# A change to a kernel

A Trainium2 kernel in Tile for eight cores. Each change is traced through the code before it is run; then its result is given, and at the end why.

## The inputs

From the reference program:

~~~python
kernel_name = 'mk_decoder_preln_d1_seqx_r4_62aa09'
~~~

The reference program's inputs, by name, type and shape, before any split over the cores:

~~~text
x: bfloat16 [16, 256, 512]
ctx_2048: bfloat16 [16, 256, 512]
L0_attn_w_down_q: bfloat16 [384, 512]
L0_attn_b_down_q: bfloat16 [384]
L0_attn_w_up_q: bfloat16 [512, 384]
L0_attn_b_up_q: bfloat16 [512]
L0_attn_w_down_kv: bfloat16 [128, 512]
L0_attn_b_down_kv: bfloat16 [128]
L0_attn_w_up_k: bfloat16 [512, 128]
L0_attn_b_up_k: bfloat16 [512]
L0_attn_w_up_v: bfloat16 [512, 128]
L0_attn_b_up_v: bfloat16 [512]
L0_attn_wq_r: bfloat16 [512, 384]
L0_attn_bq_r: bfloat16 [512]
L0_attn_wk_r: bfloat16 [512, 128]
L0_attn_bk_r: bfloat16 [512]
L0_attn_wo: bfloat16 [512, 512]
L0_attn_bo: bfloat16 [512]
L0_xattn_ssm_kernel: bfloat16 [32, 512]
L0_xattn_D: bfloat16 [32]
L0_ffn_router_w: bfloat16 [512, 16]
L0_ffn_gate_w: bfloat16 [16, 512, 192]
L0_ffn_up_w: bfloat16 [16, 512, 192]
L0_ffn_down_w: bfloat16 [16, 192, 512]
~~~

## The kernel

This version passes the check below.

~~~python
import numpy as np
from contextlib import ExitStack
import concourse.bass as bass
import concourse.tile as tile
from concourse import mybir
from concourse.libnrt import PhysicalAddress, logical_to_physical_core_id
from concourse.replica_groups import get_dma_mask_from_physical
F32 = mybir.dt.float32
F32R = mybir.dt.float32r
BF = mybir.dt.bfloat16
I32 = mybir.dt.int32
U32 = mybir.dt.uint32
AF = mybir.ActivationFunctionType
ALU = mybir.AluOpType
AX = mybir.AxisListType
P = 128
D = 512
NT = 4
NE = 16
FF = 192
SL = 64
def input_shard_spec():
    b = ("core_a", "core_b", "hbm")
    return {"x": (b, None, None), "ctx_2048": (b, None, None)}
def _rope_tables():
    exps = np.arange(0, 4, 2, dtype=np.float64)
    tn = (1.0 / (10000.0**exps / 512.0)).astype(np.float32)
    ang = np.outer(np.arange(256, dtype=np.float32), tn).astype(np.float32).astype(np.float64)
    cos, sin = np.cos(ang), np.sin(ang)
    tab = np.zeros((64, 256), np.float32)
    for f in range(4):
        i = f // 2
        tab[f] = cos[:, i] - 1.0
        tab[32 + f] = (-sin[:, i]) if f % 2 == 0 else sin[:, i]
    return tab
def kernel(tc, ins, outs):
    import ml_dtypes
    nc = tc.nc
    out = outs[0]
    PE, V, A, G, S = nc.tensor, nc.vector, nc.scalar, nc.gpsimd, nc.sync
    eye = np.eye(P, dtype=np.float32)
    sel = np.zeros((P, P), np.float32)
    psel = np.zeros((P, P), np.float32)
    for c in range(4):
        sel[c, c] = 1.0
        sel[32 + c, c] = 1.0
        psel[c, c] = 1.0
        psel[c ^ 1, 32 + c] = 1.0
    upper = np.triu(np.ones((P, P), np.float32), 1)
    s4 = np.zeros((P, 4), np.float32)
    for j in range(4):
        for g in range(4):
            s4[32 * j + g, g] = 1.0
    iota16 = np.tile(np.arange(NE, dtype=np.float32), (P, 1))
    slot = np.tile(np.repeat(np.arange(SL, dtype=np.float32) - 256.0, 4), (P, 1))
    cst = np.concatenate([eye, psel, sel, upper, s4, iota16, slot], axis=1)
    NC = cst.shape[1]
    cdram = nc.inline_tensor(np.ascontiguousarray(cst.astype(ml_dtypes.bfloat16)), name="consts")
    rdram = nc.inline_tensor(_rope_tables(), name="ropetab")
    kscr = nc.dram_tensor("kscr", [32, 640], BF)
    es = ExitStack()
    pc = es.enter_context(tc.tile_pool(name="pc", bufs=1))
    pw = es.enter_context(tc.tile_pool(name="pw", bufs=2))
    ar = es.enter_context(tc.tile_pool(name="arena", bufs=1))
    ph = {"es": None}
    def phase(nb, no=0):
        if ph["es"] is not None:
            ph["es"].close()
        e_ = ph["es"] = ExitStack()
        n = ph["n"] = ph.get("n", 0) + 1
        def pool(kind, bufs):
            return e_.enter_context(
                tc.tile_pool(name=f"{kind}{n}", bufs=bufs, space=bass.MemoryType.PSUM, reuse_waits="tile")
            )
        ph["pp"] = pool("pp", nb)
        if no:
            ph["o"] = pool("po", no)
    def bank(dt=F32, shape=(P, 512)):
        return ph["pp"].tile(list(shape), dt, name="bank", tag="bank")
    def obank():
        return ph["o"].tile([P, 512], F32, name="ob", tag="ob")
    phase(8)
    R1, R2, R3 = 0, 74 * 1024, 120 * 1024
    cur = {}
    def at(region, shape, dt, name, off=None, bufs=1):
        n = int(np.prod(shape[1:])) * mybir.dt.size(dt)
        if off is not None:
            cur[region] = off
        o = cur.get(region, 0)
        cur[region] = o + -(-n // 32) * 32 * bufs
        return ar.tile(list(shape), dt, name=name, tag=name, offset=region + o, bufs=bufs)
    A.preload_act_table_set("natural_log_exp_and_others")
    xb = pc.tile([P, NT, D], BF, name="xb")
    xv = ins["x"][:, :, :].rearrange("b (s p) d -> p (b s) d", p=P)
    S.dma_start(xb[:, 0:2, :], xv[:, 0:2, :])
    C = pc.tile([P, NC], BF, name="C")
    A.dma_start(C[:], cdram[:, :])
    S.dma_start(xb[:, 2:4, :], xv[:, 2:4, :])
    eyeB, pselB, selB, upB = C[:, 0:128], C[:, 128:256], C[:, 256:384], C[:, 384:512]
    W = {}
    def load_nat(name, rows, cols, region=R1):
        t = at(region, (P, rows // P, cols), BF, "n_" + name)
        S.dma_start(t[:], ins["L0_attn_" + name][:, :].rearrange("(r p) c -> p r c", p=P))
        W[name] = t
    load_nat("w_down_q", 384, 512)
    load_nat("w_down_kv", 128, 512)
    kn = at(R1, (32, 640), BF, "kn")
    G.memset(kn[:], 0.0)
    S.dma_start(kn[:, 127:639], ins["L0_xattn_ssm_kernel"][:, :])
    dn = pc.tile([32, 1], BF, name="dn")
    S.dma_start(dn[:], ins["L0_xattn_D"][:].rearrange("(p o) -> p o", o=1))
    cx = at(R1, (P, NT, D), BF, "cx")
    S.dma_start(cx[:], ins["ctx_2048"][:, :, :].rearrange("b (s p) d -> p (b s) d", p=P))
    bT = at(R1, (24, P), BF, "bT")
    r0 = 0
    for name, n in (("b_down_q", 3), ("b_down_kv", 1), ("b_up_q", 4), ("bq_r", 4), ("b_up_k", 4), ("bk_r", 4), ("b_up_v", 4)):
        S.dma_start(bT[r0 : r0 + n, :], ins["L0_attn_" + name][:].rearrange("(r p) -> r p", p=P))
        r0 += n
    load_nat("w_up_k", 512, 128)
    load_nat("wk_r", 512, 128)
    load_nat("w_up_q", 512, 384)
    load_nat("wq_r", 512, 384)
    tab = at(R1, (64, 256), F32, "tab")
    S.dma_start(tab[:], rdram[:, :])
    brow = at(R1, (1, D), BF, "brow")
    S.dma_start(brow[:], ins["L0_attn_bo"][:].rearrange("(o d) -> o d", o=1))
    load_nat("w_up_v", 512, 128)
    rwB = pc.tile([P, 4, NE], BF, name="rwB")
    S.dma_start(rwB[:], ins["L0_ffn_router_w"][:, :].rearrange("(k p) e -> p k e", p=P))
    load_nat("wo", 512, 512)
    epsT = pc.tile([P, 1], F32, name="epsT")
    V.memset(epsT[:], 1e-5)
    oneB = pc.tile([P, P], BF, name="oneB")
    V.memset(oneB[:], 1.0)
    eyeF = pc.tile([P, P], F32, name="eyeF")
    V.tensor_copy(eyeF[:], eyeB)
    io16 = pc.tile([P, NE], F32, name="io16")
    G.tensor_copy(io16[:], C[:, 516 : 516 + NE])
    slots = C[:, 516 + NE : 516 + NE + 4 * SL]
    selR = at(R1, (P, P), F32R, "selR")
    G.tensor_copy(selR[:], selB)
    seltR = at(R2, (P, 4, P), F32R, "seltR")
    for g in range(4):
        G.tensor_copy(seltR[:, g, :], C[:, 512 + g : 513 + g].to_broadcast([P, P]))
    rw = pc.tile([P, 4, NE], F32R, name="rw")
    G.tensor_copy(rw[:], rwB[:])
    nhalf = pc.tile([P, 1], F32, name="nhalf")
    V.memset(nhalf[:], -0.5)
    def ln_stats(src, pool=False):
        st = pw.tile([P, 6], F32, name="st", tag="st", bufs=4)
        V.bn_stats(st[:], src)
        mv = pw.tile([P, 2], F32, name="mv", tag="mv", bufs=4)
        V.bn_aggr(mv[:], st[:])
        rs = pw.tile([P, 2], F32, name="rs", tag="rs", bufs=4)
        if pool:
            G.tensor_scalar(rs[:, 1:2], mv[:, 1:2], 1e-5, None, op0=ALU.add)
            G.tensor_tensor(rs[:, 0:1], rs[:, 1:2], nhalf[:], op=ALU.pow)
            return mv[:, 0:1], rs[:, 0:1]
        A.activation(rs[:, 1:2], mv[:, 1:2], AF.Ln, bias=epsT[:, 0:1])
        A.activation(rs[:, 0:1], rs[:, 1:2], AF.Exp, scale=-0.5)
        return mv[:, 0:1], rs[:, 0:1]
    xnT = at(R1, (P, 4, 512), F32R, "xnT")
    mvs = pc.tile([P, NT, 2], F32, name="mvs")
    rss = pc.tile([P, 2, NT], F32, name="rss")
    for t0 in range(0, NT, 2):
        for t in range(t0, t0 + 2):
            st = pw.tile([P, 6], F32, name="st", tag="st", bufs=4)
            V.bn_stats(st[:], xb[:, t, :])
            V.bn_aggr(mvs[:, t, :], st[:])
        A.activation(rss[:, 1, t0 : t0 + 2], mvs[:, t0 : t0 + 2, 1], AF.Ln, bias=epsT[:, 0:1])
        A.activation(rss[:, 0, t0 : t0 + 2], rss[:, 1, t0 : t0 + 2], AF.Exp, scale=-0.5)
    for t in range(NT):
        mean, rstd = mvs[:, t, 0:1], rss[:, 0, t : t + 1]
        xn = at(R1, (P, D), F32, "xn", bufs=2) if t == 0 else ar.tile([P, D], F32, name="xn", tag="xn", bufs=2, offset=xn_off)
        if t == 0:
            xn_off = R1 + cur[R1] - 2 * 2048
        V.tensor_scalar(xn[:], xb[:, t, :], mean, rstd, op0=ALU.subtract, op1=ALU.mult)
        tp = bank()
        for k in range(4):
            PE.transpose(tp[:, 128 * k : 128 * k + 128], xn[:, 128 * k : 128 * k + 128], eyeF[:])
        A.copy(xnT[:, :, 128 * t : 128 * t + 128], tp[:].rearrange("p (k c) -> p k c", k=4))
    evi = [0]
    def evac(dst, src):
        evi[0] += 1
        if evi[0] % 2:
            V.tensor_copy(dst, src)
        else:
            A.copy(dst, src)
    def wtrans(names, cblks, rblks, dt, name, region=R1):
        T = at(region, (P, cblks, rblks * P), dt, name)
        for cb in range(cblks):
            b_ = bank()
            for r in range(rblks):
                for i, n in enumerate(names):
                    PE.matmul(
                        b_[:, P * r : P * r + P],
                        lhsT=W[n][:, r, P * cb : P * cb + P],
                        rhs=eyeB,
                        start=(i == 0),
                        stop=(i == len(names) - 1),
                    )
            evac(T[:, cb, :], b_[:, : rblks * P])
        return T
    def wrope(n, cblks, name):
        T = at(R1, (P, cblks, P), F32R, name)
        b_ = bank()
        for cb in range(cblks):
            PE.matmul(b_[:, P * cb : P * cb + P], lhsT=W[n][:, 0, P * cb : P * cb + P], rhs=pselB, start=True, stop=True)
        evac(T[:].rearrange("p a b -> p (a b)"), b_[:, : cblks * P])
        return T
    WdqT = wtrans(["w_down_q"], 4, 3, F32R, "WdqT")
    WdkvT = wtrans(["w_down_kv"], 4, 1, F32R, "WdkvT")
    bP = pc.tile([P, 24], F32, name="bP")
    b_ = bank()
    PE.matmul(b_[:, 0:24], lhsT=bT[:], rhs=C[0:24, 0:24], start=True, stop=True)
    V.tensor_copy(bP[:], b_[:, 0:24])
    bdq, bdkv = bP[:, 0:3], bP[:, 3:4]
    bq = pc.tile([P, 4], F32, name="bq")
    V.tensor_add(bq[:], bP[:, 4:8], bP[:, 8:12])
    bk = pc.tile([P, 4], F32, name="bk")
    V.tensor_add(bk[:], bP[:, 12:16], bP[:, 16:20])
    brB = pc.tile([P, 2], BF, name="brB")
    V.tensor_copy(brB[:, 0:1], bP[:, 8:9])
    V.tensor_copy(brB[:, 1:2], bP[:, 16:17])
    b_ = bank()
    PE.matmul(b_[:, 0:2], lhsT=pselB, rhs=brB[:], start=True, stop=True)
    rb = pc.tile([P, 2], F32, name="rb")
    V.tensor_copy(rb[:], b_[:, 0:2])
    V.tensor_add(kn[:, 127:128], kn[:, 127:128], dn[:])
    S.dma_start(kscr[:, :], kn[:])
    y = at(R3, (P, 4, 32, 2, 40), BF, "y")
    cw = at(R3, (P, 4, 32, 2, 12), BF, "cw")
    cr_off = cur[R1]
    cur[R1] += 2048
    for t in range(NT):
        b, hh = t // 2, t % 2
        cr = ar.tile([P, D], BF, name="cr", tag="cr", bufs=2, offset=R1 + cr_off)
        G.tensor_copy(cr[:], cx[:, t, ::-1])
        tb = bank(BF, (P, 4, 16, 8))
        for k in range(4):
            PE.transpose(
                tb[:, k, :, :].rearrange("p a b -> p (a b)"), cr[:, P * (3 - k) : P * (3 - k) + P], eyeB
            )
        A.copy(cw[:, :, 16 * hh : 16 * hh + 16, b, 0:8], tb[:])
        A.copy(cw[:, :, 16 * hh : 16 * hh + 16, b, 8:12], tb[:, :, :, 0:4])
    Toff = cur[R3]
    cur[R3] += 3 * 4096
    kvoff = cur[R3]
    cur[R3] += 3 * 5120
    conv_state = {}
    def conv_load(hq):
        T = ar.tile([P, 4, 512], BF, name="T", tag="T", bufs=3, offset=R3 + Toff)
        S.dma_start(T[:], bass.AP(kscr, 640 * 4 * hq, [[1, P], [640, 4], [1, 512]]))
        conv_state[("T", hq)] = T
    def conv_kv(ho, eng):
        kv = ar.tile([P, 4, 8, 2, 5, 8], BF, name="kv", tag="kv", bufs=3, offset=R3 + kvoff)
        c8 = cw[:, :, 8 * ho : 8 * ho + 8, :, :].rearrange("p m h b i -> p m (h b) i")
        for d in range(5):
            eng.tensor_mul(
                kv[:, :, :, :, d, :].rearrange("p m h b i -> p m (h b) i"), c8[:, :, :, 0:8], c8[:, :, :, d : d + 8]
            )
        conv_state[("kv", ho)] = kv
    def conv_head(h, use_act):
        T, kv = conv_state[("T", h // 4)], conv_state[("kv", h // 8)]
        b_ = bank(F32, (P, 4, 80))
        for d in range(4):
            PE.matmul(
                b_[:, d:4, :],
                lhsT=T[:, h % 4, P * d : P * d + P],
                rhs=kv[:, 0 : 4 - d, h % 8, :, :, :].rearrange("p m b d i -> p m (b d i)"),
                start=(d == 0),
                stop=(d == 3),
                skip_group_check=True,
            )
        dst = y[:, :, h, :, :].rearrange("p l b c -> p l (b c)")
        if use_act:
            A.copy(dst, b_[:])
        else:
            V.tensor_copy(dst, b_[:])
    ckT = at(R1, (P, 512), F32R, "ckT")
    b_ = bank()
    for k in range(4):
        PE.matmul(b_[:], lhsT=WdkvT[:, k, :], rhs=xnT[:, k, :], start=(k == 0), stop=(k == 3))
    A.activation(ckT[:], b_[:], AF.Identity, bias=bdkv[:, 0:1])
    cqT = at(R1, (P, 3, 512), F32R, "cqT")
    for m in range(3):
        b_ = bank()
        for k in range(4):
            PE.matmul(b_[:], lhsT=WdqT[:, k, P * m : P * m + P], rhs=xnT[:, k, :], start=(k == 0), stop=(k == 3))
        A.activation(cqT[:, m, :], b_[:], AF.Identity, bias=bdq[:, m : m + 1])
    for hq in range(3):
        conv_load(hq)
    conv_kv(0, V)
    conv_kv(1, G)
    WkT = wtrans(["w_up_k", "wk_r"], 1, 4, F32R, "WkT")
    WrkT = wrope("wk_r", 1, "WrkT")
    WqT = wtrans(["w_up_q", "wq_r"], 3, 4, F32R, "WqT")
    WrqT = wrope("wq_r", 3, "WrqT")
    WvT = wtrans(["w_up_v"], 1, 4, F32R, "WvT")
    rt = ar.tile([64, 2, 512], F32R, name="rt", tag="rt", offset=xn_off)
    def up(WT, WrT, src, nk, bias, rbc, ri, name):
        T = at(R2, (P, 4, 512), F32R, name)
        ab = bank()
        for k in range(nk):
            PE.matmul(ab[:], lhsT=WrT[:, k, :], rhs=src(k), start=(k == 0), stop=(k == nk - 1))
        for b in range(2):
            V.scalar_tensor_tensor(
                rt[:, ri, 256 * b : 256 * b + 256],
                ab[0:64, 256 * b : 256 * b + 256],
                rbc[0:64, :],
                tab[:],
                op0=ALU.add,
                op1=ALU.mult,
            )
        for g in (1, 2, 3, 0):
            b_ = bank()
            for k in range(nk):
                PE.matmul(
                    b_[:],
                    lhsT=WT[:, k, P * g : P * g + P],
                    rhs=src(k),
                    start=(k == 0),
                    stop=(k == nk - 1 and g > 0),
                )
            if g == 0:
                PE.matmul(b_[:], lhsT=selR[0:64, :], rhs=rt[:, ri, :], start=False, stop=True)
            A.activation(T[:, g, :], b_[:], AF.Identity, bias=bias[:, g : g + 1])
        return T
    kT = up(WkT, WrkT, lambda k: ckT[:], 1, bk, rb[:, 1:2], 0, "kT")
    qT = up(WqT, WrqT, lambda k: cqT[:, k, :], 3, bq, rb[:, 0:1], 1, "qT")
    vS = at(R2, (P, NT, D), BF, "vS")
    att_off = cur[R2]
    for t in range(NT):
        b_ = bank()
        PE.matmul(b_[:], lhsT=ckT[:, P * t : P * t + P], rhs=WvT[:, 0, :], start=True, stop=True)
        evac(vS[:, t, :], b_[:])
    cur[R2] = 38 * 1024
    woT = wtrans(["wo"], 4, 4, BF, "woT", region=R2)
    bvB = pc.tile([P, 4], BF, name="bvB")
    V.tensor_copy(bvB[:], bP[:, 20:24])
    b_ = bank()
    for g in range(4):
        PE.matmul(b_[0:1, :], lhsT=bvB[:, g : g + 1], rhs=woT[:, g, :], start=(g == 0), stop=(g == 3))
    crow = pc.tile([1, D], F32R, name="crow")
    V.tensor_add(crow[:], b_[0:1, :], brow[:])
    oneR = pc.tile([1, P], F32R, name="oneR")
    V.tensor_copy(oneR[:], oneB[0:1, :])
    x1 = pc.tile([P, NT, D], F32R, name="x1")
    eyeR = pc.tile([P, P], F32R, name="eyeR")
    G.tensor_copy(eyeR[:], eyeB)
    aT = at(R2, (P, 4, 512), BF, "aT")
    cur[R2] = att_off
    scale = 1.0 / np.sqrt(32.0)
    mx = at(R2, (P, 2, 2, P), F32, "mx")
    V.memset(mx[:], 0.0)
    nm = at(R2, (P, 512), F32R, "nm")
    pToff = R2 + cur[R2]
    cur[R2] += 3 * 4096
    def att_scores(b, g):
        sb = [bank() for j in range(4)]
        for qh in range(2):
            for j in range(4):
                PE.matmul(
                    sb[j][:, 256 * qh : 256 * qh + 256],
                    lhsT=qT[32 * j : 32 * j + 32, g, 256 * b + P * qh : 256 * b + P * qh + P],
                    rhs=kT[32 * j : 32 * j + 32, g, 256 * b : 256 * b + 256],
                    start=True,
                    stop=True,
                )
        for j in range(4):
            V.reduce_max(
                mx[:, b, :, 32 * j + g],
                sb[j][:].rearrange("p (q k) -> p q k", q=2),
                axis=AX.X,
            )
    def att_max(b):
        b_ = bank()
        for qh in range(2):
            PE.transpose(b_[:, P * qh : P * qh + P], mx[:, b, qh, :], eyeF[:])
        A.mul(nm[:, 256 * b : 256 * b + 256], b_[:, :256], -1.0)
    def att_exp(b, g):
        pT = ar.tile([P, 4, 2, 256], BF, name="pT", tag="pT", bufs=3, offset=pToff)
        sb = [bank() for j in range(4)]
        for kb in range(2):
            for j in range(4):
                PE.matmul(
                    sb[j][:, 256 * kb : 256 * kb + 256],
                    lhsT=kT[32 * j : 32 * j + 32, g, 256 * b + P * kb : 256 * b + P * kb + P],
                    rhs=qT[32 * j : 32 * j + 32, g, 256 * b : 256 * b + 256],
                    start=True,
                    stop=False,
                )
            for j in range(4):
                PE.matmul(
                    sb[j][:, 256 * kb : 256 * kb + 256],
                    lhsT=seltR[32 * j : 32 * j + 32, g, :],
                    rhs=nm[32 * j : 32 * j + 32, 256 * b : 256 * b + 256],
                    start=False,
                    stop=True,
                )
        for j in range(4):
            A.activation(
                pT[:, j, :, :].rearrange("p k q -> p (k q)"), sb[j][:], AF.Exp, scale=float(scale)
            )
        return pT
    def att_pv(b, g, pT):
        o_ = bank()
        for den in range(2):
            for kb in range(2):
                for j in range(4):
                    h = 4 * g + j
                    PE.matmul(
                        o_[32 * j : 32 * j + 32, 256 * den : 256 * den + 256],
                        lhsT=oneB[:, 0:32] if den else vS[:, 2 * b + kb, 32 * h : 32 * h + 32],
                        rhs=pT[:, j, kb, :],
                        start=(kb == 0),
                        stop=(kb == 1),
                    )
        rc = pw.tile([P, 256], F32, name="rc", tag="rc")
        A.activation(rc[:], o_[:, 256:512], AF.Ln)
        A.activation(rc[:], rc[:], AF.Exp, scale=-1.0)
        V.tensor_mul(aT[:, g, 256 * b : 256 * b + 256], o_[:, 0:256], rc[:])
    qw = pc.tile([P, 4, NT, 16, 12], BF, name="qw")
    st8 = {}
    def ln_apply(dst, src, mean, rstd):
        nb = pw.tile([P, 1], F32, name="nb", tag="nb", bufs=4)
        G.tensor_scalar(nb[:], mean, rstd, -1.0, op0=ALU.mult, op1=ALU.mult)
        A.activation(dst, src, AF.Identity, bias=nb[:, 0:1], scale=rstd)
    def stA(t):
        b_ = bank()
        for g in range(4):
            PE.matmul(b_[:], lhsT=aT[:, g, P * t : P * t + P], rhs=woT[:, g, :], start=(g == 0), stop=False)
        PE.matmul(b_[:], lhsT=oneR[:], rhs=crow[:], start=False, stop=False)
        PE.matmul(b_[:], lhsT=eyeB, rhs=xb[:, t, :], start=False, stop=True)
        mean, rstd = ln_stats(b_[:], t >= 2)
        A.copy(x1[:, t, :], b_[:])
        qx = pw.tile([P, D], BF, name="qx", tag="qx")
        if t < 2:
            V.tensor_scalar(qx[:], b_[:], mean, rstd, op0=ALU.subtract, op1=ALU.mult)
        else:
            ln_apply(qx[:], b_[:], mean, rstd)
        st8[t] = qx
    def stB(t):
        qx = st8[t]
        tb = bank(BF, (P, 4, 16, 8))
        for k in range(4):
            PE.transpose(tb[:, k, :, :].rearrange("p a b -> p (a b)"), qx[:, P * k : P * k + P], eyeB)
        A.copy(qw[:, :, t, :, 0:8], tb[:])
        A.copy(qw[:, :, t, :, 8:12], tb[:, :, :, 0:4])
    x2 = x1[:].bitcast(F32)
    def stC(t):
        b, hh = t // 2, t % 2
        hs = slice(16 * hh, 16 * hh + 16)
        pr = ar.tile([P, 8, 4, 16, 8], BF, name="pr", tag="pr", bufs=2, offset=R1 + 49152)
        yy = y[:, :, hs, b, :].rearrange("p l h (d i) -> p d l h i", d=5)
        q_ = qw[:, :, t, :, :]
        for d in range(5):
            V.tensor_mul(pr[:, d, :, :, :], yy[:, d], q_[:, :, :, d : d + 8])
        for d in range(1, 4):
            V.tensor_mul(pr[:, 4 + d, :, :, d:8], yy[:, d, :, :, 0 : 8 - d], q_[:, :, :, 0 : 8 - d])
            V.tensor_mul(pr[:, 4 + d, :, :, 0:d], yy[:, d, :, :, 8 - d : 8], q_[:, :, :, 8 - d : 8])
        st8[t] = pr
    def stD(t):
        pr = st8[t]
        b_ = st8[t] = bank()
        for i in range(8):
            for lb in range(4):
                PE.matmul(
                    b_[:, P * lb : P * lb + P],
                    lhsT=pr[:, i, lb, :, :].rearrange("p h i -> p (h i)"),
                    rhs=eyeB,
                    start=(i == 0 and lb == 0),
                    stop=False,
                    skip_group_check=True,
                )
        PE.matmul(b_[:], lhsT=eyeR[:], rhs=x1[:, t, :], start=False, stop=True, skip_group_check=True)
    masks = pc.tile([P, NT, NE], BF, name="masks")
    fT_ = {}
    fB, pms, wsel, selT, selW = {}, {}, {}, {}, {}
    def stE(t):
        b_ = st8[t]
        mean, rstd = ln_stats(b_[:], True)
        A.copy(x2[:, t, :], b_[:])
        f = ar.tile([P, D], F32, name="f", tag="f", bufs=2, offset=R3 + Toff)
        ln_apply(f[:], b_[:], mean, rstd)
        fB[t] = pc.tile([P, D], BF, name=f"fB{t}")
        G.tensor_copy(fB[t][:], f[:])
        st8[t] = f
    def stF(t):
        f = st8[t]
        tp = bank()
        for k in range(4):
            PE.transpose(tp[:, P * k : P * k + P], f[:, P * k : P * k + P], eyeF[:])
        fT = ar.tile([P, 4, P], F32R, name="fT", tag="fT", bufs=2, offset=R3 + Toff + 4096)
        A.copy(fT[:], tp[:].rearrange("p (k c) -> p k c", k=4))
        fT_[t] = fT
        lg = bank(F32, (P, NE))
        for k in range(4):
            PE.matmul(lg[:], lhsT=fT[:, k, :], rhs=rw[:, k, :], start=(k == 0), stop=(k == 3))
        L = lg
        m8 = pw.tile([P, 8], F32, name="m8", tag="m8")
        i8 = pw.tile([P, 8], U32, name="i8", tag="i8")
        V.max(m8[:], L[:])
        V.max_index(i8[:], m8[:], L[:])
        i2 = pw.tile([P, 2], F32, name="i2", tag="i2")
        V.tensor_copy(i2[:], i8[:, 0:2])
        oh = pw.tile([P, 2, NE], F32, name="oh", tag="oh")
        V.tensor_tensor(
            oh[:],
            io16[:].rearrange("p (o e) -> p o e", o=1).to_broadcast([P, 2, NE]),
            i2[:].rearrange("p (k o) -> p k o", o=1).to_broadcast([P, 2, NE]),
            op=ALU.is_equal,
        )
        V.tensor_add(masks[:, t, :], oh[:, 0, :], oh[:, 1, :])
        dz = pw.tile([P, 2], F32, name="dz", tag="dz")
        G.tensor_sub(dz[:, 0:1], m8[:, 0:1], m8[:, 1:2])
        st8[t] = (oh, dz)
    def stW(t):
        oh, dz = st8[t]
        A.activation(dz[:, 1:2], dz[:, 0:1], AF.Tanh, scale=0.5)
        wt = pw.tile([P, 2], F32, name="wt", tag="wt")
        G.tensor_scalar(wt[:, 0:1], dz[:, 1:2], 0.5, 0.5, op0=ALU.mult, op1=ALU.add)
        G.tensor_scalar(wt[:, 1:2], dz[:, 1:2], -0.5, 0.5, op0=ALU.mult, op1=ALU.add)
        ju = pw.tile([P, 2, NE], F32, name="ju", tag="ju")
        G.tensor_mul(ju[:], oh[:], wt[:].rearrange("p (k o) -> p k o", o=1).to_broadcast([P, 2, NE]))
        wsel[t] = pc.tile([P, NE], BF, name=f"wsel{t}")
        G.tensor_add(wsel[t][:], ju[:, 0, :], ju[:, 1, :])
    def stG(t):
        po = bank(F32, (P, NE))
        t0 = t - t % 2
        if t % 2:
            PE.matmul(po[:], lhsT=oneB[:], rhs=masks[:, t0, :], start=True, stop=False)
        PE.matmul(po[:], lhsT=upB, rhs=masks[:, t, :], start=(t == t0), stop=True)
        pms[t] = pc.tile([P, NE], BF, name=f"pm{t}")
        V.scalar_tensor_tensor(pms[t][:], masks[:, t, :], -256.0, po[:], op0=ALU.mult, op1=ALU.add)
        selT[t] = select(ar.tile([P, 4, SL, 4], BF, name="selT", tag="selT", bufs=4, offset=R1 + 65536), pms[t], slots)
    def over_c(v):
        return v.rearrange("p (i o e) -> p i o e", i=4, o=1).to_broadcast([P, 4, SL, 4])
    def select(dst, pm, slots_):
        V.tensor_tensor(
            dst[:],
            over_c(pm[:]),
            slots_.rearrange("p (o c e) -> p o c e", o=1, e=4).to_broadcast([P, 4, SL, 4]),
            op=ALU.is_equal,
        )
        return dst
    def weigh(dst, sel_, t):
        G.tensor_mul(
            dst[:],
            sel_[:].rearrange("p i c e -> p i e c"),
            wsel[t][:].rearrange("p (i e o) -> p i e o", i=4, o=1).to_broadcast([P, 4, 4, SL]),
        )
        return dst
    def stH(t):
        selW[t] = weigh(
            ar.tile([P, 4, 4, SL], BF, name="selW", tag="selW", bufs=4, offset=R2 + 38 * 1024), selT[t], t
        )
    gu = at(R1, (P, 2, NE, 4 * FF), BF, "gu", off=0)
    def load_gu(e4):
        es_ = slice(2 * e4, 2 * e4 + 2)
        S.dma_start(gu[:, 0, es_, :], ins["L0_ffn_gate_w"][es_, :, :].rearrange("e (p k) f -> p e (k f)", k=4))
        S.dma_start(gu[:, 1, es_, :], ins["L0_ffn_up_w"][es_, :, :].rearrange("e (p k) f -> p e (k f)", k=4))
    conv_kv(2, V)
    nh = [0]
    def conv(*eng):
        for e_ in eng:
            h = nh[0]
            nh[0] += 1
            conv_head(h, e_ == "a")
            if h == 7:
                conv_kv(3, G)
            if h % 4 == 3 and h < 20:
                conv_load(3 + h // 4)
    pTs = {}
    for g in range(4):
        att_scores(0, g)
        conv(*"aaa")
    conv(*"aaaa")
    att_max(0)
    for g in range(4):
        pTs[g] = att_exp(0, g)
        conv(*"a")
        if g:
            att_pv(0, g - 1, pTs[g - 1])
        conv(*"d")
        att_scores(1, g)
        conv(*"a")
        load_gu(2 * g)
        load_gu(2 * g + 1)
    att_pv(0, 3, pTs[3])
    conv(*"ad")
    att_max(1)
    conv(*"ad")
    pTs[0] = att_exp(1, 0)
    stA(0)
    pTs[1] = att_exp(1, 1)
    att_pv(1, 0, pTs[0])
    stA(1)
    stB(0)
    pTs[2] = att_exp(1, 2)
    att_pv(1, 1, pTs[1])
    stC(0)
    stB(1)
    pTs[3] = att_exp(1, 3)
    att_pv(1, 2, pTs[2])
    stD(0)
    stC(1)
    att_pv(1, 3, pTs[3])
    stE(0)
    stD(1)
    stA(2)
    stE(1)
    phase(6, 2)
    stF(0)
    stA(3)
    stF(1)
    stG(0)
    stG(1)
    wz = pw.tile([P, 1], F32, name="wz", bufs=1)
    A.activation(wz[:], fT_[1][:, 3, 0:1].bitcast(F32), AF.Silu)
    stW(0)
    stW(1)
    dw = at(R2, (96, NE, 2 * D), BF, "dw", off=0)
    for e2 in range(8):
        es_ = slice(2 * e2, 2 * e2 + 2)
        S.dma_start(dw[:, es_, :], ins["L0_ffn_down_w"][es_, :, :].rearrange("e (p k) f -> p e (k f)", k=2))
    eoff = [R3 + kvoff, R1 + 49152]
    class Quad:
        offs = {}
        def __init__(self, b, i, sel_, wsel_, extra=False):
            self.b, self.i, self.sel, self.wsel, self.x = b, i, sel_, wsel_, extra
            self.iq = bass.ds(i, 1) if extra else slice(i, i + 1)
            self.gu, self.dw, self.e0 = gu, dw, 4 * i
            if extra:
                self.e0 = 0
                self.gu = ar.tile([P, 2, 4, 4 * FF], BF, name="x_gu", tag="x_gu", offset=R3)
                self.dw = ar.tile([96, 4, 2 * D], BF, name="x_dw", tag="x_dw", offset=R3 + 12288)
                for g in range(2):
                    V.tensor_copy(self.gu[:, g, :, :], gu[:, g, bass.ds(i * 4, 4), :])
                V.tensor_copy(self.dw[:], dw[:, bass.ds(i * 4, 4), :])
        def et(self, shape, dt, name, bufs):
            if self.x:
                name, bufs = "x_" + name, 1
            if name not in self.offs:
                n = int(np.prod(shape[1:])) * mybir.dt.size(dt)
                self.offs[name] = eoff[self.x]
                eoff[self.x] += -(-n // 32) * 32 * bufs
            return ar.tile(list(shape), dt, name=name, tag=name, bufs=bufs, offset=self.offs[name])
        def stage1(self):
            self.xT = self.et((P, 4, 4, SL), BF, "xT", 4)
            for kk in range(2):
                xb_ = bank(F32, (P, 2, 4 * SL))
                for k in range(2):
                    for t in range(2):
                        PE.matmul(
                            xb_[:, k, :],
                            lhsT=fB[2 * self.b + t][:, 2 * kk + k : D : 4],
                            rhs=self.sel[t][:, self.iq, :, :].rearrange("p o c e -> p (o c e)"),
                            start=(t == 0),
                            stop=(t == 1),
                        )
                (A.copy if kk or not self.b else V.tensor_copy)(
                    self.xT[:, 2 * kk : 2 * kk + 2, :, :], xb_[:].rearrange("p k (c e) -> p k e c", e=4)
                )
        def stage2(self):
            self.hh = self.et((P, 2, FF), BF, "hh_", 2)
            gbs = [bank(F32, (P, 2, FF)) for h in range(2)]
            for h in range(2):
                for k in range(4):
                    for j in range(2):
                        PE.matmul(
                            gbs[h][SL * j : SL * j + SL, :, :],
                            lhsT=self.xT[:, k, 2 * h + j, :],
                            rhs=self.gu[:, :, self.e0 + 2 * h + j, FF * k : FF * k + FF],
                            start=(k == 0),
                            stop=(k == 3),
                        )
            for h in range(2):
                sg = self.et((P, FF), F32, "sg", 2)
                A.activation(sg[:], gbs[h][:, 0, :], AF.Silu)
                V.tensor_mul(self.hh[:, h, :], gbs[h][:, 1, :], sg[:])
        def stage3(self):
            tb = bank(BF, (P, 2, 2, 2, P))
            for h in range(2):
                for t in range(2):
                    PE.transpose(
                        tb[:, 1, h, t, :],
                        self.wsel[t][:, self.iq, 2 * h : 2 * h + 2, :].rearrange("p o e c -> p (o e c)"),
                        eyeB,
                    )
            for h in range(2):
                for k in range(2):
                    PE.transpose(tb[0:96, 0, h, k, :], self.hh[:, h, k:FF:2], eyeB)
            self.hT = self.et((96, 2, 2, P), BF, "hT", 4)
            self.sR = self.et((P, 2, 2, P), BF, "sR", 4)
            V.tensor_copy(self.hT[:], tb[0:96, 0])
            V.tensor_copy(self.sR[:], tb[:, 1])
        def stage4(self):
            obs = [bank() for h in range(2)]
            for h in range(2):
                for k in range(2):
                    for j in range(2):
                        PE.matmul(
                            obs[h][SL * j : SL * j + SL, :],
                            lhsT=self.hT[:, h, k, SL * j : SL * j + SL],
                            rhs=self.dw[:, self.e0 + 2 * h + j, D * k : D * k + D],
                            start=(k == 0),
                            stop=(k == 1),
                        )
            self.eo = self.et((P, 2, D), BF, "eo", 2)
            for h in range(2):
                A.copy(self.eo[:, h, :], obs[h][:])
        def stage5(self, ob, first, last):
            for h in range(2):
                for t in range(2):
                    PE.matmul(
                        ob[t][:],
                        lhsT=self.sR[:, h, t, :],
                        rhs=self.eo[:, h, :],
                        start=(first and h == 0),
                        stop=(last and h == 1),
                    )
        def stage4h(self, c):
            ob = bank(F32, (P, 2, D // 2))
            for h in range(2):
                for k in range(2):
                    for j in range(2):
                        o_ = D * k + c * (D // 2)
                        PE.matmul(
                            ob[SL * j : SL * j + SL, h, :],
                            lhsT=self.hT[:, h, k, SL * j : SL * j + SL],
                            rhs=dw[:, 4 * self.i + 2 * h + j, o_ : o_ + D // 2],
                            start=(k == 0),
                            stop=(k == 1),
                        )
            self.eo = self.et((P, 2, D // 2), BF, "eoh", 4)
            A.copy(self.eo[:], ob[:])
        def stage5h(self, ob, first, last):
            for h in range(2):
                for t in range(2):
                    PE.matmul(
                        ob[:, t, :],
                        lhsT=self.sR[:, h, t, :],
                        rhs=self.eo[:, h, :],
                        start=(first and h == 0 and t == 0),
                        stop=(last and h == 1),
                        skip_group_check=True,
                    )
    Quad.offs["eo"] = Quad.offs["eoh"] = R1 + 49152
    Quad.offs["sR"] = R1 + 49152 + 4096
    eoff[1] += 8192
    NQ = NE // 4
    X = {}
    obs_ = {}
    def experts(b, lo, hi):
        if b not in X:
            X[b] = [Quad(b, i, (selT[2 * b], selT[2 * b + 1]), (selW[2 * b], selW[2 * b + 1])) for i in range(NQ)]
        for i in range(lo, hi):
            if 0 <= i + 4 < NQ:
                X[b][i + 4].stage1()
            if 0 <= i + 3 < NQ:
                X[b][i + 3].stage2()
            if 0 <= i + 2 < NQ:
                X[b][i + 2].stage3()
            if b:
                continue
            if 0 <= i + 1 < NQ:
                X[b][i + 1].stage4()
            if i >= 0:
                if i == 0:
                    obs_[b] = [obank(), obank()]
                X[b][i].stage5(obs_[b], i == 0, i == NQ - 1)
    stH(0)
    stH(1)
    experts(0, -4, -3)
    stB(2)
    stB(3)
    experts(0, -3, -2)
    stC(2)
    experts(0, -2, -1)
    stD(2)
    stC(3)
    experts(0, -1, 0)
    stE(2)
    stD(3)
    stE(3)
    stF(2)
    experts(0, 0, 1)
    stF(3)
    stG(2)
    experts(0, 1, 2)
    stG(3)
    stW(2)
    stW(3)
    stH(2)
    stH(3)
    po = bank(F32, (P, 2, NE))
    for tt in range(NT):
        PE.matmul(po[:, tt // 2, :], lhsT=oneB[:], rhs=masks[:, tt, :], start=(tt % 2 == 0), stop=(tt % 2 == 1))
    cmax = pc.tile([P, 1], F32, name="cmax")
    V.reduce_max(cmax[:], po[:], axis=AX.XY)
    cmi = pc.tile([P, 1], I32, name="cmi")
    V.tensor_copy(cmi[:], cmax[:])
    experts(0, 2, 3)
    experts(1, -4, -3)
    experts(0, 3, NQ)
    experts(1, -3, -2)
    cnt = nc.values_load(cmi[0:1, 0:1], min_val=0, max_val=256)
    with tc.If(cnt > SL):
        sl_ = pc.tile([P, 4 * SL], BF, name="sl_")
        V.tensor_copy(sl_[:], slots)
        with tc.For_i(0, 256 - SL, SL):
            V.tensor_scalar(sl_[:], sl_[:], float(SL), None, op0=ALU.add)
            for b in range(2):
                sel_, wsel_ = [], []
                for t in range(2):
                    o_ = R3 + Toff + 2048 * t
                    sel_.append(
                        select(ar.tile([P, 4, SL, 4], BF, name=f"x_s{t}", tag=f"x_s{t}", offset=o_), pms[2 * b + t], sl_[:])
                    )
                    o_ += 4096
                    wsel_.append(
                        weigh(ar.tile([P, 4, 4, SL], BF, name=f"x_w{t}", tag=f"x_w{t}", offset=o_), sel_[t], 2 * b + t)
                    )
                with tc.For_i(0, NQ, 1) as i:
                    ex = Quad(b, i, sel_, wsel_, True)
                    ex.stage1()
                    ex.stage2()
                    ex.stage3()
                    ex.stage4()
                    ob = [bank(), bank()]
                    ex.stage5(ob, True, True)
                    for t in range(2):
                        V.tensor_add(x2[:, 2 * b + t, :], x2[:, 2 * b + t, :], ob[t][:])
    mine = [at(R3, (P, 2, 2, D // 2), BF, f"mine{b}", off=(16 + 2 * b) * 1024) for b in range(2)]
    every = [
        at(R3, (P, 8, 2, D // 2), BF, f"every{t}", off=(0, 8, 20, 28)[t] * 1024) for t in range(NT)
    ]
    ov = out[:, :, :].rearrange("(r b) (s p) (c d) -> p b s c r d", b=2, p=P, c=2)
    def ovq(q):
        if q < 2:
            return ov[:, 0, q, :, :, :].rearrange("p c r d -> p r c d")
        return ov[:, 1, :, q - 2, :, :].rearrange("p s r d -> p r s d")
    with tc.collective(
        replica_groups=[list(range(8))], shared_outs=[e_[:] for e_ in every], sems=NT
    ) as cc:
        def exchange(send, recv, first=False):
            for arm in tc.SwitchCoreId([mybir.EngineType.Pool, mybir.EngineType.SP], n=128):
                r = arm.logical % 8
                root = PhysicalAddress.from_phys(
                    logical_to_physical_core_id(arm.logical - r, arm.node_id_4), node_id=arm.node_id_4
                )
                if r:
                    mask = get_dma_mask_from_physical(arm.pa.phys, root.phys)
                    for t in send:
                        cc.remote_dma(
                            every[t][:, r, :, :],
                            mine[t // 2][:, t % 2, :, :],
                            remote_sem=cc.sems[t],
                            pid=root.pnc,
                            routing_id=root.rid,
                            dma_engine_mask=mask,
                        )
                else:
                    if first:
                        cc.wait_entry_barrier(synchronizes=[e_[:] for e_ in every])
                    total = 0
                    for o in range(1, 8):
                        ph = logical_to_physical_core_id(arm.logical + o, arm.node_id_4)
                        total += bin(get_dma_mask_from_physical(ph, root.phys)).count("1")
                    for t in send:
                        S.dma_start(ovq(t)[:, 0, :, :], mine[t // 2][:, t % 2, :, :])
                    for t in recv:
                        cc.wait_inc(cc.sems[t], total, acquire=[every[t][:]])
                        if t < 2:
                            S.dma_start(ovq(t)[:, 1:8, :, :], every[t][:, 1:8, :, :])
                        else:
                            for c in range(2):
                                S.dma_start(ovq(t)[:, 1:8, c, :], every[t][:, 1:8, c, :])
        for t in range(2):
            V.tensor_add(
                mine[0][:, t, :, :].rearrange("p c d -> p (c d)"), obs_[0][t][:], x2[:, t, :]
            )
        exchange((0, 1), (0, 1), first=True)
        experts(1, -2, 1)
        Q = X[1]
        x2v = x2[:, 2:4, :].rearrange("p t (c d) -> p c t d", c=2)
        half = [None, None]
        def s4(c, i):
            Q[i].stage4h(c)
        def s5(c, i):
            if i == 0:
                half[c] = ph["o"].tile([P, 2, D // 2], F32, name="obh", tag="ob")
            Q[i].stage5h(half[c], i == 0, i == NQ - 1)
        def done(c):
            V.tensor_add(mine[1][:, c, :, :], half[c][:], x2v[:, c])
            exchange((2 + c,), (2 + c,))
        s4(0, 0)
        experts(1, 1, 2)
        s4(0, 1)
        s5(0, 0)
        s4(0, 2)
        s5(0, 1)
        s4(0, 3)
        s5(0, 2)
        s4(1, 0)
        s5(0, 3)
        done(0)
        s4(1, 1)
        s5(1, 0)
        s4(1, 2)
        s5(1, 1)
        s4(1, 3)
        s5(1, 2)
        s5(1, 3)
        done(1)
    ph["es"].close()
    es.close()
~~~

## The check

Each version is built for the chip and then run in the instruction-level simulator with its race detector on. The run must end, and the outputs must be finite and agree with the reference within bounds. A version can fail by a data race, a semaphore race, a deadlock, NaN or inf, wrong values, a read of memory that it has not written, or a refusal by the build. The simulator fills memory that was never written with NaN and refuses most reads of bytes that still belong to an earlier tile. Tile gives a tile its slot at its first write; tiles of one tag take their slots in the order in which the code first writes them, while other ready work may be reordered; a deadlock over slots is found when the kernel is built. The race detector takes semaphore waits and drains, with what follows from them, as order. Queue order serves between TensorE's matmuls and transposes, except in the row-tile case below; on another engine it does not order a compute instruction's write after an earlier compute instruction's read, whatever the distance. It also counts as data races, when nothing orders them, two engines on one PSUM bank and 32-partition quadrant, reads included; two matmuls from different row tiles of one tiling mode into one bank and quadrant; and two Pool instructions in which different Q7 cores both read or both write the same 16 partitions, the cores being counted from each operand's start partition. A wait on an engine's compute instruction covers its earlier compute instructions. Most reads of SBUF or PSUM bytes last written under another tensor's name are refused, padding included.

## Change 1, to the kernel above

~~~diff
--- before.py
+++ after.py
@@ -78,7 +78,7 @@
     def bank(dt=F32, shape=(P, 512)):
         return ph["pp"].tile(list(shape), dt, name="bank", tag="bank")
     def obank():
-        return ph["o"].tile([P, 512], F32, name="ob", tag="ob")
+        return bank()
     phase(8)
     R1, R2, R3 = 0, 74 * 1024, 120 * 1024
     cur = {}
@@ -432,21 +432,22 @@
             PE.matmul(b_[:], lhsT=aT[:, g, P * t : P * t + P], rhs=woT[:, g, :], start=(g == 0), stop=False)
         PE.matmul(b_[:], lhsT=oneR[:], rhs=crow[:], start=False, stop=False)
         PE.matmul(b_[:], lhsT=eyeB, rhs=xb[:, t, :], start=False, stop=True)
-        mean, rstd = ln_stats(b_[:], t >= 2)
-        A.copy(x1[:, t, :], b_[:])
+        mean, rstd = ln_stats(b_[:], True)
         qx = pw.tile([P, D], BF, name="qx", tag="qx")
         if t < 2:
             V.tensor_scalar(qx[:], b_[:], mean, rstd, op0=ALU.subtract, op1=ALU.mult)
         else:
             ln_apply(qx[:], b_[:], mean, rstd)
+        (A.copy if t >= 2 else V.tensor_copy)(x1[:, t, :], b_[:])
         st8[t] = qx
     def stB(t):
         qx = st8[t]
         tb = bank(BF, (P, 4, 16, 8))
         for k in range(4):
             PE.transpose(tb[:, k, :, :].rearrange("p a b -> p (a b)"), qx[:, P * k : P * k + P], eyeB)
-        A.copy(qw[:, :, t, :, 0:8], tb[:])
-        A.copy(qw[:, :, t, :, 8:12], tb[:, :, :, 0:4])
+        cp = A.copy if t >= 2 else V.tensor_copy
+        cp(qw[:, :, t, :, 0:8], tb[:])
+        cp(qw[:, :, t, :, 8:12], tb[:, :, :, 0:4])
     x2 = x1[:].bitcast(F32)
     def stC(t):
         b, hh = t // 2, t % 2
@@ -480,9 +481,9 @@
     def stE(t):
         b_ = st8[t]
         mean, rstd = ln_stats(b_[:], True)
-        A.copy(x2[:, t, :], b_[:])
         f = ar.tile([P, D], F32, name="f", tag="f", bufs=2, offset=R3 + Toff)
         ln_apply(f[:], b_[:], mean, rstd)
+        A.copy(x2[:, t, :], b_[:])
         fB[t] = pc.tile([P, D], BF, name=f"fB{t}")
         G.tensor_copy(fB[t][:], f[:])
         st8[t] = f
@@ -574,23 +575,21 @@
     pTs = {}
     for g in range(4):
         att_scores(0, g)
-        conv(*"aaa")
+        conv(*"aaaa")
     conv(*"aaaa")
     att_max(0)
     for g in range(4):
         pTs[g] = att_exp(0, g)
         conv(*"a")
+        att_scores(1, g)
         if g:
             att_pv(0, g - 1, pTs[g - 1])
-        conv(*"d")
-        att_scores(1, g)
-        conv(*"a")
         load_gu(2 * g)
         load_gu(2 * g + 1)
     att_pv(0, 3, pTs[3])
-    conv(*"ad")
+    conv(*"aaaa")
     att_max(1)
-    conv(*"ad")
+    conv(*"adad")
     pTs[0] = att_exp(1, 0)
     stA(0)
     pTs[1] = att_exp(1, 1)
@@ -610,7 +609,6 @@
     stD(1)
     stA(2)
     stE(1)
-    phase(6, 2)
     stF(0)
     stA(3)
     stF(1)
@@ -890,7 +888,7 @@
             Q[i].stage4h(c)
         def s5(c, i):
             if i == 0:
-                half[c] = ph["o"].tile([P, 2, D // 2], F32, name="obh", tag="ob")
+                half[c] = bank(F32, (P, 2, D // 2))
             Q[i].stage5h(half[c], i == 0, i == NQ - 1)
         def done(c):
             V.tensor_add(mine[1][:, c, :, :], half[c][:], x2v[:, c])
~~~

### Trace

1. The diff by hunk.
 - `obank()` now returns `bank()`: the two output accumulators move from pool `po`, tag `ob`, to pool `pp`, tag `bank`.
 - `stA`: the rstd of all four tiles is made on Pool; the `x1` copy moves below `qx` and goes to VectorE for t<2.
 - `stB`: the two `qw` copies go to VectorE for t<2.
 - `stE`: the `x2` copy moves below `ln_apply`.
 - Attention loop: conv heads are regrouped, and `att_scores(1, g)` moves above `att_pv(0, g-1)`.
 - `phase(6, 2)` is removed, so the eight-bank pool lives to the end.
 - `s5`: `half[c]` comes from `bank(F32, (P, 2, D // 2))`.

2. Name check. `ph["o"]` was read in `obank` and in `s5`, and both are rewritten. With `phase(8)` alone, `if no:` is false and `ph["o"]` never exists, but no remaining line reads it. The `ph = logical_to_physical_core_id(...)` inside `exchange` is local to that function, which calls no `bank()`. The final `ph["es"].close()` closes the one pool opened.

3. PSUM space: 8 tiles of 2 KiB are 16 KiB per partition, the whole of PSUM, and no second pool is opened. `half` has 2·256·4 = 2048 bytes, one bank. The largest bf16 tile, `(P, 2, 2, 2, P)`, has 8·128·2 = 2048 bytes.

4. Do the long-held accumulators starve the shared tag? `obs_[0]` is first written in `experts(0, 0, 1)` by `stage5` and last read at `V.tensor_add(mine[0]...)`. Meanwhile `stF(3)` takes tp and lg, `stG` one bank, `stage4` two, `stage2` two, `stage1` one at a time, and the count `po` one. Each is evacuated inside its own stage. In code order the peak is 2 held plus about 2 others, against 8.
 Inside the If: `stage1` 1, `stage2` 2, `stage3` 1, `stage4` 2, then `ob` 2, all beside the held 2; the peak is 4. The passing split gave ordinary tiles six banks, and six of eight still remain. Slots come from a free pool, so a held slot is skipped and does not block a rotation.

5. Can the now shared first-write order form a cycle? A bank after `obs_[0]`, such as that of `stF(3)`, must wait for the accumulator's first write. That write needs `X[0].sR` and `X[0].eo`, made in `experts(0, -2, -1)` and `experts(0, -1, 0)`, which need only earlier banks. `half[0]` is first written at `s5(0, 0)`, after `s4(0, 0)`, `X[3].stage3` and `s4(0, 1)`; it needs `X[1][0].sR` and the first `eoh`, both earlier. `half[1]` follows `done(0)` and `s4(1, 1)`, while `obs_[0]` was freed before the first exchange. No tile waits on something later in code, so the order is feasible.

6. Accumulation bits. `stage5` starts each of its two banks once, at first and h==0. `stage5h` starts only at h==0, t==0, which clears the bits of the whole 2 KiB bank; the t=1 columns then overwrite. By the Trainium skill on PSUM, `first_mm` affects only its own bank and quadrants, so other live tiles are untouched.

7. Is a bank reused across row tiles without order, now that the phase boundary is gone? `att_exp` writes `sb[j]` from row tile j, and `A.activation` reads the whole bank afterwards. The next owner of the slot waits for that tile's release, which depends on all its accessors. ScalarE's read in turn waited on the matmuls. The same holds for `att_pv`, read by `A.activation` and `V.tensor_mul`.

8. Conv count. First loop 4·4 = 16 heads, then 4 more give 20; second loop 4·1 gives 24; `aaaa` 28; `adad` 32. All heads 0 to 31 run once.
 Loads: h=3,7,11,15,19 load T3 to T7. T3 is loaded after head 3, T0's last user, with three buffers. `conv_kv(3, G)` comes after head 7, the last user of kv0; kv2 was made before the loop and serves heads 16 to 23. In the second loop heads 20 to 23 use T5 and kv2; 24 to 31 use T6, T7 and kv3. No head reads an absent key.

9. Arena reuse. The `load_gu` calls stay at the end of each trip, writing R1 0 to 49152. Conv tiles `T`, `kv`, `cw`, `y` lie in R3, so the regrouped heads read nothing there. `f` at `R3 + Toff` is written in `stE(0)`, after head 31 in code. Its write over the T bytes waits for their release.

10. Moved `att_scores(1, g)`. It writes `mx[:, 1, :, 32j+g]`. `att_max(0)` read `mx[:, 0]` and came earlier; `att_max(1)` still follows g=3. The remaining columns were zeroed by `V.memset(mx[:], 0.0)`. `pT` has three buffers: at g=3, `att_exp` makes pT3 with pT0 and pT1 already consumed by `att_pv`, so pT0's slot is free. In batch 1 the lag is the same.

11. `stA`. For t<2 the Pool path reads `mv` and `nhalf`, both SBUF; Pool never sees PSUM. `nhalf` is set by `V.memset`. `V.tensor_scalar` then reads `b_` with `rstd` from Pool, a dependency Tile tracks. `V.tensor_copy(x1[:, t, :], b_[:])` has one PSUM input and an F32R SBUF output, as `evac` already does for `WdqT`. Numerically (var+1e-5)^-0.5 equals the Ln/Exp result apart from rounding. V and A never read the bank at once for t<2; for t>=2, V's `bn_stats` precedes A, tracked by bank.

12. `stB`. VectorE reads a bf16 PSUM tile, legal at element-aligned addresses, and writes bf16 SBUF with the same 4·16·8 pattern that ScalarE used. `qw` columns 0 to 11 are filled before `stC` reads d to d+8, at most 12. Writer and reader are both VectorE, and the Trainium skill says same-engine read-after-write needs a semaphore; Tile emits it.

13. `stE`. `b_` is read by `bn_stats`, `ln_apply`, then `A.copy` into `x2`. The matmul reading `x1[:, t, :]` produced `b_`, so the overwrite follows it. ScalarE waiting on Pool's `nb` before the copy makes no cycle, since `nb` depends only on `mean` and `rstd`.

14. Weighing. No fault follows from the printed lines. The riskiest new access is the pair of accumulators held in tag `bank` across many allocations and the If; it closes on `phase(8)` with about 4 of 8 slots needed in code order and free-pool allocation. A slot deadlock is the residual risk, should allocation be stricter than that. The forecast is that the check passes.

Verdict before the run: it passes the check (chance of passing: 87 in 100).

### Result

The version deadlocked.

~~~text
concourse.bass_interp.DeadlockException: Deadlock detected!
Tile bank_2150 (needed by I-2108, BassTileConditionalBlock from kernel.py::807) is waiting for a slot of tag 'bank' (without tag= or offset=, a tile's tag is its name) of pool 'pp1' (bufs=8); only 2 of that tag's slots are held (by bank_1921, bank_1922), but this control-flow block can't start until as many are free as its body uses.
If the tiles on a line above must be live at the same time, raise bufs= for their tag or give some of them another tag.
Core 0, ins I-2325, InstRemoteDMABroadcastHostgenTriggerAnt from kernel.py::842 deadlocked waiting for instruction I-2224, InstTensorTensor from kernel.py::549 to start in instruction I-2325
Core 0, ins I-2325, InstRemoteDMABroadcastHostgenTriggerAnt from kernel.py::842 deadlocked waiting for instruction I-2228, InstTensorTensor from kernel.py::549 to start in instruction I-2325
Core 0, ins I-2325, InstRemoteDMABroadcastHostgenTriggerAnt from kernel.py::842 deadlocked waiting for instruction I-2243, InstTensorCopy from kernel.py::637 to start in instruction I-2325
Core 0, ins I-2325, InstRemoteDMABroadcastHostgenTriggerAnt from kernel.py::842 deadlocked waiting for instruction I-2148, InstTensorCopy from kernel.py::638 to start in instruction I-2325
Core 0, ins I-2325, InstRemoteDMABroadcastHostgenTriggerAnt from kernel.py::842 deadlocked waiting for instruction I-2222, InstTensorTensor from kernel.py::541 to start in instruction I-2325
Core 0, ins I-2325, InstRemoteDMABroadcastHostgenTriggerAnt from kernel.py::842 deadlocked waiting for instruction I-2226, InstTensorTensor from kernel.py::541 to start in instruction I-2325
Core 0, ins I-2325, InstRemoteDMABroadcastHostgenTriggerAnt from kernel.py::842 deadlocked waiting for instruction I-2245, InstTensorCopy from kernel.py::638 to start in instruction I-2325
[cut]
~~~

## Trying a fix

The message says that `bank_2150`, needed by the conditional block at line 807, waits for tag `bank` of `pp1` with bufs=8, while `bank_1921` and `bank_1922` hold two slots. The block needs all its body's slots free at entry. One inner trip draws 2+2+1+2 banks in `stage1` to `stage4` and 2 for `ob`: nine, so likely capped at eight; six are free. The holders are likely the two `obs_[0]` accumulators, read last by the `mine[0]` add after the If. `return bank()` in `obank` set this off, with `phase(6, 2)` removed; step 4 counted a running peak instead. The message is cut after the remote-DMA lines. A repair must free both accumulators before the If. Folding them into `x2` there keeps the single pool. `half` is allocated after the If and held over no block that draws banks.

~~~diff
--- before.py
+++ after.py
@@ -804,4 +804,6 @@
     experts(0, 3, NQ)
     experts(1, -3, -2)
+    for t in range(2):
+        V.tensor_add(x2[:, t, :], x2[:, t, :], obs_[0][t][:])
     cnt = nc.values_load(cmi[0:1, 0:1], min_val=0, max_val=256)
     with tc.If(cnt > SL):
@@ -877,7 +879,5 @@
                                 S.dma_start(ovq(t)[:, 1:8, c, :], every[t][:, 1:8, c, :])
         for t in range(2):
-            V.tensor_add(
-                mine[0][:, t, :, :].rearrange("p c d -> p (c d)"), obs_[0][t][:], x2[:, t, :]
-            )
+            V.tensor_copy(mine[0][:, t, :, :].rearrange("p c d -> p (c d)"), x2[:, t, :])
         exchange((0, 1), (0, 1), first=True)
         experts(1, -2, 1)
~~~

Both accumulators now have their last read before the If, so none of the eight slots stays held and the block can enter. Without overflow, the fp32 sum rounded to bf16 in `mine[0]` is unchanged; with it, the loop adds to the same `x2`, only in another order. No buffer is added. The remaining risk is a second fault hidden by the deadlock, such as a race or slot conflict from the moved copies and regrouped conv heads; the passes of steps 7 to 13 make that less likely. Chance of passing: 85 in 100.

The patched version was refused by the build.

~~~text
[INTERNAL_ERROR] [NCC_INLA001] Unhandled exception with message: === BIR verification failed ===
Reason: Instruction output is consumed by FP32r matmult I-1323 but is not rounded to FP32r
Instruction: I-1368
Opcode: TensorCopy
Instruction Source: (TensorCopy: I-1368)Source Kernel "test_kernel:timed_kernel"File "kernel.py",line 486
~~~

### A second try, on top of the first

The slot deadlock no longer appears; another fault that it hid now shows. The build says that `TensorCopy` I-1368, line 486, is unrounded, yet FP32r matmul I-1323 consumes its bytes. By the hunk numbers, line 486 is the moved `A.copy(x2[:, t, :], b_[:])` in `stE`. Counting instructions and tiles back 45 through `stE(0)`, `att_pv(1, 3)` and `stC(1)` points to the `eyeR`/`x1` matmul closing `stD(0)`. It reads the same bytes earlier; `x2` is their F32 view. The passing kernel had this alias too, so the trigger is likely the `stE` move or the `x1` copy on VectorE; the message does not say which. A repair must round every write to these bytes. Writing through `x1` does that without undoing either move; the pre-If add and the loop add need it too.

~~~diff
--- before.py
+++ after.py
@@ -484,5 +484,5 @@
         f = ar.tile([P, D], F32, name="f", tag="f", bufs=2, offset=R3 + Toff)
         ln_apply(f[:], b_[:], mean, rstd)
-        A.copy(x2[:, t, :], b_[:])
+        A.copy(x1[:, t, :], b_[:])
         fB[t] = pc.tile([P, D], BF, name=f"fB{t}")
         G.tensor_copy(fB[t][:], f[:])
@@ -805,5 +805,5 @@
     experts(1, -3, -2)
     for t in range(2):
-        V.tensor_add(x2[:, t, :], x2[:, t, :], obs_[0][t][:])
+        V.tensor_add(x1[:, t, :], x2[:, t, :], obs_[0][t][:])
     cnt = nc.values_load(cmi[0:1, 0:1], min_val=0, max_val=256)
     with tc.If(cnt > SL):
@@ -832,5 +832,5 @@
                     ex.stage5(ob, True, True)
                     for t in range(2):
-                        V.tensor_add(x2[:, 2 * b + t, :], x2[:, 2 * b + t, :], ob[t][:])
+                        V.tensor_add(x1[:, 2 * b + t, :], x2[:, 2 * b + t, :], ob[t][:])
     mine = [at(R3, (P, 2, 2, D // 2), BF, f"mine{b}", off=(16 + 2 * b) * 1024) for b in range(2)]
     every = [
~~~

Every write to the 8 KiB of `x1` now has an F32R output, so no unrounded writer is left for the build to name, whichever order it follows. `x2` stays as an F32 view for reading only. Space, slots and dependencies are unchanged. The new risk is the additional rounding of the residual before the bf16 output, which should stay within bounds. An unrounded writer of another operand or a race that neither message reached could still show. Chance of passing: 83 in 100.

The patched version passed the check.

The run confirms that the two patches together let the version build and pass; it was not run on a chip. The slot patch cures the cycle. The last try blamed likely "the `stE` move or the `x1` copy on VectorE", but the first try's add before the If was also new. The rounding of the three writes was not tested singly. The patch gives up the residual's full F32 precision. Two statements of the tries are too strong. The first said that a repair must free both accumulators before the If, but the kernel above passes with them in a tag of their own. The second said that a repair must round every write to the bytes of `x1`, but the kernel above passes with unrounded writes through `x2`.

## Why change 1 failed

The deciding rule comes from the message: a control-flow block reserves its body's slots before it starts. Before the change, pool `po` held the accumulators, so all six `bank` slots were free at the If.

A second rule showed once the slots sufficed: the build refuses an unrounded output that it takes to feed an FP32r matmul. `x1` is F32R and `x2` is its F32 view, so the copy in `stE` writes unrounded values to bytes that `stD` had read as `x1`. That matmul comes before the copy and read what `stA` had written through `x1`, so it never read the unrounded values: for this message the last patch only quiets the check. The passing kernel also wrote `x2`, and what let it through is not shown.

On a chip. The build stops while the instructions are being ordered, so no program exists and nothing reaches a chip.

The trace in hindsight. Step 4 reached the place and closed it wrongly. It counted "the peak is 4" in the body and concluded "six of eight still remain", as if a block took slots one at a time like straight-line code. The body had to be counted as one reservation against six free slots. That six had sufficed meant six with none held.

Step 5 is false where it says "No tile waits on something later in code": the If waits for a release made by the later add into `mine[0]`, and that add reads the `x2` that the If writes. Step 14 named the right risk but closed it on the same count.

Step 13 checked the order of the `x2` copy after the matmul, but not the dtype of a write to bytes that an FP32r matmul reads. The patched version writes those bytes through `x1`.

To carry over. When a PSUM accumulator is moved into a shared tag, check whether it stays live across a `tc.If` whose body uses that tag. The block needs its slots free before it starts, so a holder released only after the block deadlocks the build when it leaves fewer slots free than the block needs, even when the straight-line peak fits.
